# A change to a kernel

A Trainium2 kernel in raw Bass for eight cores. Each change is traced through the code before it is run; then its result is given, and at the end why.

## The inputs

From the reference program:

~~~python
kernel_name = 'mk_seq_postln_d1_jaxref_1024_d42590'
def setup_inputs(seed: int = 0):
    np.random.seed(seed)
    _w = jnp.asarray
    def _L0_attn_setup():
        import jax, jax.numpy as jnp
        import numpy as np
        NUM_HEADS = 16
        NEG = -1000000000.0
        def _split_heads(t, h):
            *lead, s, hd = t.shape
            return jnp.swapaxes(t.reshape(*lead, s, h, hd // h), -3, -2)
        key = jax.random.key(seed)
        ks = jax.random.split(key, 5)
        B, S, D = (4, 2048, 1024)
        scale = 1.0 / np.sqrt(D)
        return {'x': jax.random.normal(ks[0], (B, S, D), dtype=jnp.float32), 'WQ': jax.random.normal(ks[1], (D, D), dtype=jnp.float32) * scale, 'WK': jax.random.normal(ks[2], (D, D), dtype=jnp.float32) * scale, 'WV': jax.random.normal(ks[3], (D, D), dtype=jnp.float32) * scale, 'WO': jax.random.normal(ks[4], (D, D), dtype=jnp.float32) * scale}
    _L0_attn_in = _L0_attn_setup()
    def _L0_ffn_setup():
        import jax, jax.numpy as jnp
        import numpy as np
        EPS_RMS = 1e-06
        EPS_ACT = 1e-05
        def simple_rms_norm(x):
            ms = jnp.mean(jnp.square(x), axis=-1, keepdims=True)
            return x * jax.lax.rsqrt(ms + EPS_RMS)
        def activation_quant(x):
            absmax = jnp.max(jnp.abs(jax.lax.stop_gradient(x)), axis=-1, keepdims=True)
            scale = 127.0 / jnp.clip(absmax, EPS_ACT, None)
            q = jnp.clip(jnp.round(x * scale), -128.0, 127.0) / scale
            return x + jax.lax.stop_gradient(q - x)
        key = jax.random.key(seed)
        k1, k2, k3 = jax.random.split(key, 3)
        B, S, D_IN, D_OUT = (8, 8192, 1024, 1024)
        x = jax.random.normal(k1, (B, S, D_IN), dtype=jnp.float32)
        w_int8 = jax.random.randint(k2, (D_OUT, D_IN), -128, 128, dtype=jnp.int32)
        weight_scale = jnp.float32(127.0 / 0.06)
        bias = jax.random.normal(k3, (D_OUT,), dtype=jnp.float32) * 0.01
        return {'x': x, 'w_int8': w_int8, 'weight_scale': weight_scale, 'bias': bias}
    _L0_ffn_in = _L0_ffn_setup()
    _d = {
        "L0_attn_x": _L0_attn_in["x"],
        "L0_attn_WQ": _L0_attn_in["WQ"],
        "L0_attn_WK": _L0_attn_in["WK"],
        "L0_attn_WV": _L0_attn_in["WV"],
        "L0_attn_WO": _L0_attn_in["WO"],
        "L0_ffn_w_int8": _L0_ffn_in["w_int8"],
        "L0_ffn_weight_scale": _L0_ffn_in["weight_scale"],
        "L0_ffn_bias": _L0_ffn_in["bias"],
    }
    _x0 = _d["L0_attn_x"]
    _d["L0_attn_x"] = jax.random.normal(jax.random.fold_in(jax.random.key(seed), 1), (16, 2048, 1024), dtype=_x0.dtype)
    del _x0
    return _d
~~~

## The kernel

This version passes the check below. Parts that the changes do not touch are left out, as marked.

~~~python
import numpy as np
from contextlib import ExitStack
import concourse.bass as bass
import concourse.mybir as mybir
from concourse.bass_utils import run_bass_kernel_spmd
F32 = mybir.dt.float32
F16 = mybir.dt.float16
BF16 = mybir.dt.bfloat16
I32 = mybir.dt.int32
AF = mybir.ActivationFunctionType
ALU = mybir.AluOpType
AX = mybir.AxisListType
NCORE = 8
BPC = 2
S = 2048
D = 1024
EXP_SHIFT = -15.0
RNE = 1536.0
NCH = 8
NZ = 4
VS = 66
BASE = 16512
SIZES = (("wq", 16384), ("wk", 16384), ("wv", 16384), ("wo", 16384),
# ... lines 24 to 27 left out
OFF = {}
# ... lines 29 to 33 left out
class Filler:
    def __init__(self, name, ns, ready, pieces, done):
        self.name = name
        self.ns = ns
        self.ready = ready
        self.pieces = pieces
        self.done = done
def build_nc():
    nc = bass.Bass("TRN2", target_bir_lowering=False)
    x_h = nc.dram_tensor("x", [BPC, S, D], F32, kind="ExternalInput")
    xt_h = nc.dram_tensor("xt", [BPC, D, S], F32, kind="ExternalInput")
    wq_h = nc.dram_tensor("wqt", [D, D], F32, kind="ExternalInput")
    wk_h = nc.dram_tensor("wkt", [D, D], F32, kind="ExternalInput")
    wv_h = nc.dram_tensor("wvt", [D, D], F32, kind="ExternalInput")
    wo_h = nc.dram_tensor("wot", [D, D], F32, kind="ExternalInput")
    w8_h = nc.dram_tensor("w8t", [D, D], I32, kind="ExternalInput")
    ws_h = nc.dram_tensor("wsc", [1, 1], F32, kind="ExternalInput")
    bias_h = nc.dram_tensor("bias", [1, D], F32, kind="ExternalInput")
    y_h = nc.dram_tensor("y", [BPC, S, D], F32, kind="ExternalOutput")
    with ExitStack() as ctx:
        e = ctx.enter_context
        def at(name, shape, dtype, key, skip=0):
            return nc.alloc_sbuf_tensor_at(name, shape, dtype,
                                           offset=OFF[key] + skip)
        WQ = at("WQ", [128, 8192], BF16, "wq")
        WK = at("WK", [128, 8192], BF16, "wk")
        WV = at("WV", [128, 8192], BF16, "wv")
        WO = at("WO", [128, 8192], BF16, "wo")
        W8 = at("W8", [128, 8192], BF16, "w8")
        KT = at("KT", [128, 16384], BF16, "kt")
        VX = at("VX", [128, 16 * 16 * VS], BF16, "vx")
        XT0 = at("XT0", [128, 4096], BF16, "vx", 12 * 16 * VS * 2)
        XT1 = at("XT1", [128, 4096], BF16, "xt")
        QO = at("QO", [128, 8192], BF16, "qo")
        PT = at("PT", [128, 4096], BF16, "pt")
        OS = at("OS", [128, 1024], BF16, "os")
        Z = at("Z", [128, NZ * 1024], F32, "z")
        Q16 = at("Q16", [128, 1024], F16, "q16")
        QB = at("QB", [128, 1024], BF16, "q16")
        O6 = at("O6", [128, 1024], BF16, "q16")
        QT8 = at("QT8", [128, 2048], BF16, "qt8")
        BIAS = at("BIAS", [128, 1024], F32, "bias")
        MASK = at("MASK", [128, 128], BF16, "mask")
        IOT = at("IOT", [128, 128], I32, "iot")
        SM = at("SM", [128, 256], F32, "sm")
        EB = SM[:, 160:161]
        WS127 = SM[:, 161:162]
        WSB = SM[:, 162:163]
        NHALF = SM[:, 164:166]
        RINV = SM[:, 168:184]
        ps = e(nc.psum_tensor("ps", [128, 4096], F32))
        sem = {k: e(nc.semaphore("sem_" + k)) for k in
               ("t", "v", "s", "m", "x0a", "x0b", "xt", "xv", "wo", "w8", "cb", "bi")}
        for j in range(4):
            sem["wk%d" % j] = e(nc.semaphore("sem_wk%d" % j))
            sem["wq%d" % j] = e(nc.semaphore("sem_wq%d" % j))
        for j in range(2):
            sem["wv%d" % j] = e(nc.semaphore("sem_wv%d" % j))
        for j in range(8):
            sem["ot%d" % j] = e(nc.semaphore("sem_ot%d" % j))
        sem["tr"] = e(nc.semaphore("sem_tr"))
        for j in range(NZ):
            sem["xl%d" % j] = e(nc.semaphore("sem_xl%d" % j))
            sem["ys%d" % j] = e(nc.semaphore("sem_ys%d" % j))
# ... lines 98 to 101 left out
        def emit(engine, fn):
            ops[engine].append(fn)
        def bump(key, n=1):
            count[key] += n
            return (key, count[key])
        def wait(engine, *toks):
            for key, val in toks:
                if known[engine].get(key, 0) >= val:
                    continue
                known[engine][key] = val
                emit(engine, lambda eng, s=sem[key], val=val:
                     eng.wait_ge(s, val))
        def ap(t, off, *dims):
            return bass.AP(t, off, [list(d) for d in dims])
        def wslice(w_h, W, c0, c1, key):
            def f(eng):
                src = ap(w_h, c0, (D, 128), (128 * D, 8), (1, c1 - c0))
                dst = ap(W, c0, (8192, 128), (1024, 8), (1, c1 - c0))
                eng.dma_start(dst, src).then_inc(sem[key], 16)
            emit("g", f)
            return bump(key, 16)
        def xt_load(dst_t, g, k0, k1, key):
            b, qc = g // 4, g % 4
            def f(eng):
                src = ap(xt_h, b * D * S + k0 * 128 * S + qc * 512,
                         (S, 128), (128 * S, k1 - k0), (1, 512))
                dst = ap(dst_t, k0 * 512, (4096, 128), (512, k1 - k0),
                         (1, 512))
                eng.dma_start(dst, src).then_inc(sem[key], 16)
            emit("g", f)
            return bump(key, 16)
        tok_xt = {}
# ... lines 134 to 138 left out
        tok_xt[0] = (x0a, x0b)
# ... lines 140 to 147 left out
        tok_xt[1] = (xt_load(XT1, 1, 0, 8, "xt"),)
        tok_w["o"] = wslice(wo_h, WO, 0, 1024, "wo")
        tok_w["8"] = wslice(w8_h, W8, 0, 1024, "w8")
        def f(eng):
            eng.iota(IOT[:, :], [[1, 128]],
                     channel_multiplier=-1).then_inc(sem["m"], 1)
        emit("g", f)
        tok_iota = bump("m")
        def f(eng):
            eng.dma_start(WSB, ap(ws_h, 0, (0, 128), (1, 1))
                          ).then_inc(sem["cb"], 16)
        emit("y", f)
        tok_cb = bump("cb", 16)
        def f(eng):
            eng.memset(EB, EXP_SHIFT)
            eng.memset(NHALF, -0.5)
            eng.memset(ap(VX, 64, (256 * VS, 128), (VS, 12 * 16), (1, 1)),
                       1.0).then_inc(sem["v"], 1)
# ... lines 166 to 168 left out
        def f(eng):
            eng.tensor_single_scalar(MASK[:, :], IOT[:, :], 0.0, ALU.is_ge)
            eng.tensor_scalar(WS127, WSB, 1.0 / 127.0, None,
                              ALU.mult).then_inc(sem["v"], 1)
        consts_fn = f
        ops["v"], vhead = [], ops["v"]
        st = {"now": 0.0, "debt": 0.0, "evac": 0, "open": None, "dve": 0.0,
              "hold": 0.0}
        timed = []
        bg = []
        def later(ns, fn):
            timed.append((st["now"] + ns, len(timed), fn))
        def spend(ns):
            st["now"] += ns
            while True:
                due = [x for x in timed if x[0] <= st["now"]]
                if not due:
                    break
                x = min(due)
                timed.remove(x)
                x[2]()
            while (bg and st["now"] >= st["hold"]
                   and (st["dve"] <= st["now"] or len(bg) > 12)):
                cost, fn = bg.pop(0)
                dve_load(cost)
                fn()
        def dve_load(ns):
            st["dve"] = max(st["dve"], st["now"] - 800.0) + ns
        bank_free = {0: (), 1: ()}
        bank_time = {0: -1.0, 1: -1.0}
        main = []
        def bank_of(n):
            return ps[:, 3072 + n * 512:3072 + n * 512 + 512]
        def take(lst):
            for k, fl in enumerate(lst):
                if fl.ready():
                    return lst.pop(k)
            return None
        def open_bank(fl):
            n = min((0, 1), key=lambda k: bank_time[k])
            wait("t", *bank_free[n])
            return [fl, n, list(fl.pieces(n))]
        def issue(cur):
            fl, n, pieces = cur
            ns, fn = pieces.pop(0)
            fn()
            st["now"] += ns
            if not pieces:
                bank_free[n] = (fl.done(n),)
                bank_time[n] = st["now"]
                if cur is st["open"]:
                    st["open"] = None
            spend(0.0)
            return ns
        def step():
            if st["open"] is None:
                fl = take(main)
                if fl is None:
                    return 0.0
                st["open"] = open_bank(fl)
            return issue(st["open"])
        def fill(budget):
            st["debt"] += budget
            while st["debt"] > 200.0:
                ns = step()
                if ns == 0.0:
                    st["debt"] = 0.0
                    break
                st["debt"] -= ns
        def left():
            n = sum(fl.ns for fl in main)
            if st["open"] is not None:
                n += sum(p[0] for p in st["open"][2])
            return n
        def force(name):
            if st["open"] is not None and st["open"][0].name == name:
                while st["open"] is not None:
                    step()
            for fl in main:
                if fl.name == name:
                    main.remove(fl)
                    cur = open_bank(fl)
                    while cur[2]:
                        issue(cur)
                    return
        def eight(n, lhs, rhs, toks):
            out = bank_of(n)
            def piece(p):
                def go():
                    if p == 0:
                        wait("t", *toks())
                    def f(eng):
                        for kk in (2 * p, 2 * p + 1):
                            mm = eng.matmul(out, lhs(kk), rhs(kk),
                                            start=(kk == 0), stop=(kk == 7),
                                            skip_group_check=True)
                        if p == 3:
                            mm.then_inc(sem["t"], 1)
# ... lines 267 to 271 left out
        def t_tok():
            return ("t", count["t"])
        def evac_engine(g):
            qc = g % 4
            st["evac"] += 1
            i = st["evac"]
            if g < 0:
                return "s" if i % 2 else "v"
            if qc == 0:
                return "s"
            if qc == 1:
                return "s" if i % 2 else "v"
            return "v"
        def copy_out(engine, dst, src, key):
            if engine == "s":
                emit("s", lambda eng: eng.copy(dst, src).then_inc(
                    sem["s"], 1))
            else:
                dve_load(750.0)
                emit("v", lambda eng: eng.tensor_copy(dst, src).then_inc(
                    sem["v"], 1))
            return bump(engine)
        tok_q, tok_k, tok_v = {}, {}, {}
        state = {"g": -1}
        in_v = (0, 2, 5)
        def xt_of(g):
            return XT0 if g in in_v else XT1
        def proj_filler(which, g, i):
            W = WQ if which == "q" else WK
            X = xt_of(g)
            def pieces(n):
                return eight(
                    n,
                    lambda kk: W[:, kk * 1024 + i * 128:
                                 kk * 1024 + i * 128 + 128],
                    lambda kk: X[:, kk * 512:kk * 512 + 512],
                    lambda: (tok_w[which, i // 2],) + tok_xt[g])
            def done(n):
                en = evac_engine(state["g"])
                if which == "q":
                    sl = (g * 8 + i) % 16
                    dst = QO[:, sl * 512:sl * 512 + 512]
                else:
                    c0 = i * 2048 + (g % 4) * 512
                    dst = KT[:, c0:c0 + 512]
                wait(en, t_tok())
                tok = copy_out(en, dst, bank_of(n), en)
                (tok_q if which == "q" else tok_k)[g, i] = tok
                proj_left[g] -= 1
                if proj_left[g] == 0:
                    later(2500.0, lambda: next_xt(g, t))
                t = t_tok()
                return tok
            def ready():
                if g not in tok_xt:
                    return False
                if which == "q" and g >= 2:
                    return wo_left.get(g - 2, 8) == 0
                if which == "k" and g == 4:
                    return state["s_done"].get(3, -1) >= i
                return True
            return Filler((which, g, i), 1728.0, ready, pieces, done)
        def v_filler(g, r, dc):
            X = xt_of(g)
            def pieces(n):
                return eight(
                    n,
                    lambda kk: X[:, kk * 512 + r * 128:
                                 kk * 512 + r * 128 + 128],
                    lambda kk: WV[:, kk * 1024 + dc * 512:
                                  kk * 1024 + dc * 512 + 512],
                    lambda: (tok_w["v", dc],) + tok_xt[g])
            def done(n):
                en = evac_engine(state["g"])
                row = (g % 4) * 4 + r
                dst = ap(VX, row * 16 * VS + dc * 8 * VS, (256 * VS, 128),
                         (VS, 8), (1, 64))
                src = ap(ps, 3072 + n * 512, (4096, 128), (64, 8),
                         (1, 64))
                wait(en, t_tok())
                tok = copy_out(en, dst, src, en)
                tok_v[g, r, dc] = tok
                proj_left[g] -= 1
                t = t_tok()
                if proj_left[g] == 0:
                    later(2500.0, lambda: next_xt(g, t))
                return tok
            def ready():
                if g not in tok_xt:
                    return False
                if g == 4:
                    return state["o_done"].get(3, -1) >= dc * 4 + 3
                return True
            return Filler(("v", g, r, dc), 1728.0, ready, pieces, done)
        proj_left = {g: 24 for g in range(NCH)}
        def next_xt(g, t):
            if g in (2, 5):
                wait("v", t)
                emit("v", lambda eng: eng.memset(
                    ap(VX, 12 * 16 * VS + 64, (256 * VS, 128),
                       (VS, 4 * 16), (1, 1)), 1.0).then_inc(sem["v"], 1))
                tok_ones[g // 4] = bump("v")
            nxt = {0: 2, 1: 3, 3: 4, 4: 6, 6: 7}.get(g)
            if nxt is not None:
                wait("g", t)
                tok_xt[nxt] = (xt_load(xt_of(nxt), nxt, 0, 8,
                                       "xv" if nxt in in_v else "xt"),)
        tok_ones = {}
        def xt5_load(t):
            wait("g", t)
            tok_xt[5] = (xt_load(XT0, 5, 0, 8, "xv"),)
        subs = [(g, 0, 4) for g in range(NCH - 1)]
        subs += [(NCH - 1, 0, 2), (NCH - 1, 2, 2)]
        units = []
        for su, (g, q0, nq) in enumerate(subs):
            first_k = 4 * (g % 4) + q0
            for hp in range(8):
                if nq == 4:
                    kinds = ["d0", "d1", "d2"] + list(range(first_k))
                else:
                    kinds = ["e"] + list(range(0, first_k, 2))
                for kd in kinds:
                    units.append((su, hp, kd))
        tok_exp, tok_pv, tok_mask = {}, {}, {}
        tok_oe, tok_ot = {}, {}
        def s_matmuls(u):
            su, hp, kd = units[u]
            g, q0, nq = subs[su]
            k0 = 4 * (g % 4) + q0
# ... lines 401 to 412 left out
        def emit_s(u):
# ... lines 414 to 423 left out
            if u >= 2:
                wait("t", tok_exp[u - 2])
            else:
                wait("t", tok_const)
            sl = (g * 8 + hp) % 16
            def f(eng):
                for k, c0, q0, n in mm:
                    for s_ in range(2):
                        p0 = 64 * s_
                        last = eng.matmul(
                            ps[:, (u % 2) * 1024 + s_ * 512 + c0:
                               (u % 2) * 1024 + s_ * 512 + c0 + n],
                            KT[p0:p0 + 64, hp * 2048 + k * 128:
                               hp * 2048 + k * 128 + 128],
                            QO[p0:p0 + 64, sl * 512 + q0:
                               sl * 512 + q0 + n],
                            start=True, stop=True, skip_group_check=True)
                last.then_inc(sem["t"], 1)
            emit("t", f)
            tok = bump("t")
            if u + 1 == len(units) or units[u + 1][1] != hp:
                state["s_done"][su] = hp
            wait("s", tok)
            if u >= 4:
                wait("s", tok_pv[u - 4])
# ... lines 449 to 466 left out
            if kd in ("d0", "d1", "d2", "e"):
                wait("g", tok_exp[u], tok_consts2[0])
                m0, step_, nb = {"d0": (0, 128, 1), "d1": (0, 128, 2),
                                 "d2": (256, 128, 1), "e": (0, 256, 2)}[kd]
# ... lines 471 to 473 left out
                emit("g", lambda eng: eng.tensor_tensor(
                    blk, blk, msk, ALU.mult).then_inc(sem["m"], 1))
                tok_mask[u] = bump("m")
            spend(100.0 + 216.0)
# ... lines 478 to 496 left out
        def o_place(su, hp):
            nq = subs[su][2]
            if nq == 4:
                return 2048, 512, False
            return 2048 + ((su * 8 + hp) % 2) * 512, nq * 65, True
        def emit_pv(u, items, last_of_unit):
# ... lines 503 to 515 left out
            o_at, o_head, one = o_place(su, hp)
            wait("t", tok_exp[u])
            for k, _, _ in items:
                key = (b * 4 + k // 4, k % 4, hp // 4)
                force(("v",) + key)
                wait("t", tok_v[key])
                if k >= 12:
                    wait("t", tok_ones[b])
            pt0 = (u % 4) * 1024
            items = list(items)
            def f(eng):
                for j, (k, q, c0) in enumerate(items):
                    for s_ in range(2):
                        h = hp * 2 + s_
                        last = eng.matmul(
                            ps[:, o_at + s_ * o_head + q * 65:
                               o_at + s_ * o_head + q * 65 + 65],
                            PT[:, pt0 + s_ * 512 + c0:
                               pt0 + s_ * 512 + c0 + 128],
                            VX[:, (k * 16 + h) * VS:(k * 16 + h) * VS + 65],
                            start=(n0 + j == 0 and not (one and s_)),
                            stop=(n0 + j == total - 1
                                  and not (one and not s_)),
                            skip_group_check=True)
                last.then_inc(sem["t"], 1)
# ... lines 541 to 550 left out
        def o_out(su, hp):
# ... lines 552 to 561 left out
            if su == 0 and i >= 2:
                out, o_row, o0 = ((O6, 1024, (i - 2) * 512) if i < 4 else
                                  (QT8, 2048, (i - 4) * 512))
            r0 = 168 + (i % 2) * 8
            o_at, o_head, _ = o_place(su, hp)
            def f(eng):
                eng.reciprocal(ap(SM, r0, (256, 128), (4, 2), (1, nq)),
                               ap(ps, o_at + 64, (4096, 128), (o_head, 2),
                                  (65, nq)))
                eng.drain()
                eng.tensor_tensor(
                    ap(out, o0, (o_row, 128), (64, 2), (128, nq), (1, 64)),
                    ap(ps, o_at, (4096, 128), (o_head, 2), (65, nq), (1, 64)),
                    ap(SM, r0, (256, 128), (4, 2), (1, nq), (0, 64)),
                    ALU.mult).then_inc(sem["v"], 1)
            emit("v", f)
            dve_load(1100.0)
            tok_oe[su, hp] = bump("v")
            wait("y", tok_oe[su, hp])
            c0 = ((g * 8 + hp) % 16) * 512 + q0 * 128
            key = "ot%d" % (i % 2 if i >= 8 else i)
            emit("y", lambda eng: eng.dma_start_transpose(
                ap(QO, c0, (8192, 128), (128, nq), (1, 128)),
                out[:, o0:o0 + nq * 128]).then_inc(sem[key], 16))
            tok_ot[su, hp] = bump(key, 16)
            if hp == 7:
                later(5500.0, lambda: state["ot_all"].add(su))
        tok_x, tok_store, tok_sm, tok_q16, tok_qt8 = {}, {}, {}, {}, {}
        tok_sm2, tok_out = {}, {}
        tflag = {"qt8": set(), "resid": set()}
        wo_left = {}
        def zt(n, c0=0, c1=1024):
            z0 = (n % NZ) * 1024
            return Z[:, z0 + c0:z0 + c1]
        def sm(n, c0, c1):
            s0 = (n % 4) * 40
            return SM[:, s0 + c0:s0 + c1]
        def rows(t_h, n):
            g, r = n // 4, n % 4
            return ap(t_h, (g // 4) * S * D + ((g % 4) * 512 + r * 128) * D,
                      (D, 128), (1, D))
        def x_load(n):
            if n >= 4 * NCH:
                return
            if n >= NZ:
                wait("y", tok_store[n - NZ])
            key = "xl%d" % (n % NZ)
            emit("y", lambda eng: eng.dma_start(
                zt(n), rows(x_h, n)).then_inc(sem[key], 16))
            tok_x[n] = bump(key, 16)
        def wo_filler(n, dc):
            g, r = n // 4, n % 4
            su = g if g < NCH - 1 else g + r // 2
            def pieces(m):
                return eight(
                    m,
                    lambda kk: QO[:, ((g * 8 + kk) % 16) * 512 + r * 128:
                                  ((g * 8 + kk) % 16) * 512 + r * 128 + 128],
                    lambda kk: WO[:, kk * 1024 + dc * 512:
                                  kk * 1024 + dc * 512 + 512],
                    lambda: (tok_w["o"],) + tuple(tok_ot[su, h]
                                                  for h in range(8)))
            def done(m):
                wo_left[g] = wo_left.get(g, 8) - 1
                wait("v", t_tok(), tok_x[n])
                dve_load(750.0)
                z = zt(n, dc * 512, dc * 512 + 512)
                emit("v", lambda eng: eng.scalar_tensor_tensor(
                    z, bank_of(m), 1.0, z, ALU.mult, ALU.add
                ).then_inc(sem["v"], 1))
                tok = bump("v")
                if dc == 1:
                    z_stats(n)
                return tok
            return Filler(("wo", n, dc), 1728.0,
                          lambda: su in state["ot_all"] and n in tok_x,
                          pieces, done)
        def z_stats(n):
            def col(j):
                return sm(n, j, j + 1)
            def part(j):
                z = zt(n, j * 512, j * 512 + 512)
                def stats(eng):
                    if j == 0:
                        eng.drain()
                    eng.bn_stats(sm(n, 16 + 6 * j, 22 + 6 * j), z)
                def high(eng):
                    eng.tensor_reduce(col(2 + j), z, AX.X, ALU.max)
                def low(eng):
                    eng.tensor_reduce(col(4 + j), z, AX.X, ALU.min)
                for f in (stats, high, low):
                    bg.append((750.0, lambda f=f: emit("v", f)))
            part(0)
            part(1)
            def f(eng):
                eng.drain()
                eng.bn_aggr(sm(n, 0, 2), sm(n, 16, 28))
                eng.tensor_tensor(col(2), col(2), col(3), ALU.max)
                eng.tensor_tensor(col(4), col(4), col(5), ALU.min)
                eng.drain()
                eng.tensor_scalar(col(30), col(1), 1e-5, None, ALU.add)
                eng.tensor_scalar(col(31), col(1), 1.0 + 1e-6, 1e-11,
                                  ALU.mult, ALU.add)
                eng.tensor_scalar(col(12), col(0), -1.0, None, ALU.mult)
                eng.tensor_scalar(col(8), col(2), col(0), None,
                                  ALU.subtract)
                eng.tensor_scalar(col(4), col(4), col(0), -1.0,
                                  ALU.subtract, ALU.mult)
                eng.drain()
                eng.tensor_tensor(col(9), col(8), col(4),
                                  ALU.max).then_inc(sem["v"], 1)
            def go():
                emit("v", f)
                wait("g", bump("v"))
                emit("g", lambda eng: eng.tensor_tensor(
                    sm(n, 6, 8), sm(n, 30, 32), NHALF, ALU.pow).then_inc(
                        sem["m"], 1))
                tok = bump("m")
                later(1500.0, lambda: bg.insert(0, (1200.0,
                                                    lambda: scales(n, tok))))
            bg.append((1400.0, go))
        def scales(n, tok):
            def col(j):
                return sm(n, j, j + 1)
            wait("v", tok)
            def f(eng):
                eng.tensor_scalar(col(10), col(9), col(7), 1e-5,
                                  ALU.mult, ALU.max)
                eng.drain()
                eng.reciprocal(col(11), col(10))
                eng.tensor_scalar(col(15), col(10), WS127, None, ALU.mult)
                eng.drain()
                eng.tensor_scalar(col(13), col(11), col(7), 127.0,
                                  ALU.mult, ALU.mult)
                eng.drain()
                eng.tensor_scalar(col(14), col(13), col(12), RNE,
                                  ALU.mult, ALU.add).then_inc(sem["v"], 1)
            emit("v", f)
            tok_sm[n] = bump("v")
            later(1500.0, lambda: quant(n))
        def quant(n):
            if n and n - 1 not in tok_qt8:
                later(300.0, lambda: quant(n))
                return
            wait("s", tok_sm[n])
            if n:
                wait("s", tok_qt8[n - 1])
            emit("s", lambda eng: eng.activation(
                Q16[:, :], zt(n), AF.Identity, bias=sm(n, 14, 15),
                scale=sm(n, 13, 14)).then_inc(sem["s"], 1))
            tok_q16[n] = bump("s")
            def integers():
                wait("v", tok_q16[n])
                emit("v", lambda eng: eng.tensor_scalar(
                    QB[:, :], Q16[:, :], -RNE, None, ALU.add).then_inc(
                        sem["v"], 1))
                turn(n, bump("v"))
            later(2200.0, lambda: bg.insert(0, (400.0, integers)))
            def resid(j):
                wait("v", tok_q16[n], tok_bias)
                z = zt(n, j * 512, j * 512 + 512)
                emit("v", lambda eng: eng.scalar_tensor_tensor(
                    z, z, sm(n, 6, 7), BIAS[:, j * 512:j * 512 + 512],
                    ALU.mult, ALU.add))
                if j == 1:
                    tflag["resid"].add(n)
            def queue_resid():
                bg.append((750.0, lambda: resid(0)))
                bg.append((750.0, lambda: resid(1)))
            later(2500.0, queue_resid)
        def turn(n, tok):
            if n >= 2 and n - 2 not in tok_ffn:
                later(300.0, lambda: turn(n, tok))
                return
            wait("y", tok)
            if n >= 2:
                wait("y", tok_ffn[n - 2])
            t0 = (n % 2) * 1024
            emit("y", lambda eng: eng.dma_start_transpose(
                ap(QT8, t0, (2048, 128), (128, 8), (1, 128)),
                QB[:, :]).then_inc(sem["tr"], 16))
            tok_qt8[n] = bump("tr", 16)
            later(4000.0, lambda: tflag["qt8"].add(n))
        tok_ffn = {}
        def ffn_filler(n, dc):
            def pieces(m):
                return eight(
                    m,
                    lambda kk: QT8[:, (n % 2) * 1024 + kk * 128:
                                   (n % 2) * 1024 + kk * 128 + 128],
                    lambda kk: W8[:, kk * 1024 + dc * 512:
                                  kk * 1024 + dc * 512 + 512],
                    lambda: (tok_w["8"], tok_qt8[n]))
            def done(m):
                if dc == 1:
                    tok_ffn[n] = t_tok()
                wait("v", t_tok(), tok_sm[n])
                dve_load(800.0)
                z = zt(n, dc * 512, dc * 512 + 512)
                def f(eng):
                    if dc == 0:
                        eng.drain()
                    eng.scalar_tensor_tensor(
                        z, bank_of(m), sm(n, 15, 16), z, ALU.mult, ALU.add
                    ).then_inc(sem["v"], 1)
                emit("v", f)
                tok = bump("v")
                if dc == 1:
                    y_stats(n)
                return tok
            return Filler(("ffn", n, dc), 1728.0,
                          lambda: n in tflag["qt8"] and n in tflag["resid"],
                          pieces, done)
        def y_stats(n):
            def part(j):
                def f(eng):
                    if j == 0:
                        eng.drain()
                    eng.bn_stats(sm(n, 16 + 6 * j, 22 + 6 * j),
                                 zt(n, j * 512, j * 512 + 512))
                bg.append((750.0, lambda: emit("v", f)))
            part(0)
            part(1)
            def f(eng):
                eng.drain()
                eng.bn_aggr(sm(n, 28, 30), sm(n, 16, 28))
                eng.drain()
                eng.tensor_scalar(sm(n, 30, 31), sm(n, 29, 30), 1e-5, None,
                                  ALU.add).then_inc(sem["v"], 1)
            def go():
                emit("v", f)
                on_act = state["g"] % 4 <= 1
                wait("g", bump("v"))
                def power(eng):
                    i = eng.tensor_tensor(sm(n, 31, 32), sm(n, 30, 31),
                                          SM[:, 164:165], ALU.pow)
                    if on_act:
                        eng.drain()
                        i = eng.tensor_scalar(
                            sm(n, 32, 33), sm(n, 28, 29), sm(n, 31, 32),
                            -1.0, ALU.mult, ALU.mult)
                    i.then_inc(sem["m"], 1)
                emit("g", power)
                tok_sm2[n] = bump("m")
                later(1800.0, lambda: out(n, on_act))
            bg.append((700.0, go))
        def out(n, on_act):
            if on_act:
                wait("s", tok_sm2[n])
                emit("s", lambda eng: eng.activation(
                    zt(n), zt(n), AF.Identity, bias=sm(n, 32, 33),
                    scale=sm(n, 31, 32)).then_inc(sem["s"], 1))
                store(n, bump("s"))
            else:
                def go():
                    wait("v", tok_sm2[n])
                    emit("v", lambda eng: eng.tensor_scalar(
                        zt(n), zt(n), sm(n, 28, 29), sm(n, 31, 32),
                        ALU.subtract, ALU.mult).then_inc(sem["v"], 1))
                    store(n, bump("v"))
                bg.append((900.0, go))
        def store(n, tok):
            wait("y", tok)
            key = "ys%d" % (n % NZ)
            emit("y", lambda eng: eng.dma_start(
                rows(y_h, n), zt(n)).then_inc(sem[key], 16))
            tok_store[n] = bump(key, 16)
            later(4000.0, lambda: x_load(n + NZ))
        state["s_done"], state["o_done"] = {}, {}
        state["ot_all"] = set()
        tok_consts2 = [None]
        ops["v"] = vhead
        emit("v", consts_fn)
        tok_consts2[0] = bump("v")
        for i in range(8):
            main.append(proj_filler("k", 0, i))
            main.append(proj_filler("q", 0, i))
        for dc in range(2):
            for r in range(4):
                main.append(v_filler(0, r, dc))
        while main or st["open"]:
            step()
# ... lines 844 to 850 left out
        def chunk_list(g):
            P = [4 * (g - 1) + r for r in range(4)]
            wo = [[wo_filler(n, dc) for dc in range(2)] for n in P] \
                if g else [[]] * 4
            ff = [[ffn_filler(n, dc) for dc in range(2)] for n in P] \
                if g else [[]] * 4
            if g + 1 < NCH:
                k = [[proj_filler("k", g + 1, i)] for i in range(8)]
                q = [[proj_filler("q", g + 1, i)] for i in range(8)]
                v = [[v_filler(g + 1, r, dc)] for dc in range(2)
                     for r in range(4)]
            else:
                k = q = v = [[]] * 8
            late = []
            if g == 3:
                order = [wo[0], wo[1], k[0], ff[0], wo[2], k[1],
                         ff[1], wo[3], k[2], q[0], ff[2],
                         q[1], k[3], q[2], ff[3], v[0], v[1], q[3],
                         v[2], v[3]]
                late = [v[4], v[5], v[6], v[7], k[4], q[4], k[5], q[5],
                        k[6], q[6], k[7], q[7]]
            else:
                order = [wo[0], wo[1], k[0], k[1], k[2], k[3], ff[0],
                         wo[2], k[4], k[5], ff[1], k[6], wo[3], k[7],
                         v[0], ff[2], v[1], v[2], v[3], ff[3],
                         v[4], v[5], v[6], v[7], q[0], q[1], q[2], q[3]]
                late = [q[4], q[5], q[6], q[7]]
                if g in (2, 5):
                    order, late = order + late, []
            return sum(order, []), sum(late, [])
        def behind(tiles):
            fl = [wo_filler(n, dc) for n in tiles for dc in range(2)]
            fl += [ffn_filler(n, dc) for n in tiles for dc in range(2)]
            return fl
        carry = []
        pairs = {}
        for p in range(len(units) // 2):
            pairs.setdefault(subs[units[2 * p][0]][0], []).append(p)
        npair = len(units) // 2
        def pv_pair(p, gap, between=None):
            if p < 0:
                gap()
                if between is not None:
                    between()
                gap()
                return
            c, d = 2 * p, 2 * p + 1
            cu, cm = pv_lists(c)
            du, dm = pv_lists(d)
            emit_pv(c, cu, not cm)
            if units[c][:2] != units[d][:2]:
                if cm:
                    wait("t", tok_mask[c])
                    emit_pv(c, cm, True)
                gap()
                if between is not None:
                    between()
                emit_pv(d, du, not dm)
            else:
                gap()
                if between is not None:
                    between()
                emit_pv(d, du, not dm)
                if cm:
                    wait("t", tok_mask[c])
                    emit_pv(c, cm, True)
            if dm:
                wait("t", tok_mask[d])
                emit_pv(d, dm, True)
            gap()
        for g in range(NCH):
            state["g"] = g
            mine, late = chunk_list(g)
            if g == NCH - 1:
                mine += behind([4 * g, 4 * g + 1])
            main.extend(carry)
            main.extend(mine)
            carry = late
            todo = 2 * len(pairs[g])
            gaps = [todo]
            def gap():
                fill(left() / max(1, gaps[0]))
                gaps[0] -= 1
            for p in pairs[g]:
                emit_s(2 * p)
                if g % 4 == 3:
                    pv_pair(p - 1, gap, lambda p=p: emit_s(2 * p + 1))
                else:
                    emit_s(2 * p + 1)
                    pv_pair(p - 1, gap)
        state["g"] = NCH
        def gap():
            fill(1728.0)
        pv_pair(npair - 1, gap)
        main.extend(behind([4 * NCH - 2, 4 * NCH - 1]))
        while main or st["open"] or timed or bg:
            if step() == 0.0:
                spend(100.0)
        for n in range(4 * NCH - NZ, 4 * NCH):
            wait("y", tok_store[n])
        @block.tensor
        def _(eng):
            for fn in ops["t"]:
                fn(eng)
        @block.vector
        def _(eng):
            for fn in ops["v"]:
                fn(eng)
        @block.scalar
        def _(eng):
            for fn in ops["s"]:
                fn(eng)
        @block.gpsimd
        def _(eng):
            for fn in ops["g"]:
                fn(eng)
        @block.sync
        def _(eng):
            for fn in ops["y"]:
                fn(eng)
    return nc
_NC_CACHE = None
def kernel(L0_attn_x, L0_attn_WQ, L0_attn_WK, L0_attn_WV, L0_attn_WO,
# ... lines 974 to 983 left out
    bias = np.asarray(L0_ffn_bias, np.float32).reshape(1, D)
    if _NC_CACHE is None:
        _NC_CACHE = build_nc()
# ... lines 987 to 999 left out
~~~

## The check

Each version is built for the chip and then run in the instruction-level simulator with its race detector on. The run must end, and the outputs must be finite and agree with the reference within bounds. A version can fail by a data race, a semaphore race, a deadlock, NaN or inf, wrong values, a read of memory that it has not written, or a refusal by the build. The simulator fills memory that was never written with NaN and refuses most reads of bytes that still belong to an earlier tile.

## Change 1, to the kernel above

~~~diff
--- before.py
+++ after.py
@@ -205,7 +205,9 @@
                     return lst.pop(k)
             return None
         def open_bank(fl):
-            n = min((0, 1), key=lambda k: bank_time[k])
+            held = st["open"][1] if st["open"] is not None else None
+            n = min((k for k in (0, 1) if k != held),
+                    key=lambda k: bank_time[k])
             wait("t", *bank_free[n])
             return [fl, n, list(fl.pieces(n))]
         def issue(cur):
@@ -323,7 +325,7 @@
                 t = t_tok()
                 return tok
             def ready():
-                if g not in tok_xt:
+                if g not in xt_there:
                     return False
                 if which == "q" and g >= 2:
                     return wo_left.get(g - 2, 8) == 0
@@ -357,13 +359,14 @@
                     later(2500.0, lambda: next_xt(g, t))
                 return tok
             def ready():
-                if g not in tok_xt:
+                if g not in xt_there:
                     return False
                 if g == 4:
                     return state["o_done"].get(3, -1) >= dc * 4 + 3
                 return True
             return Filler(("v", g, r, dc), 1728.0, ready, pieces, done)
         proj_left = {g: 24 for g in range(NCH)}
+        xt_there = {0, 1}
         def next_xt(g, t):
             if g in (2, 5):
                 wait("v", t)
@@ -376,10 +379,12 @@
                 wait("g", t)
                 tok_xt[nxt] = (xt_load(xt_of(nxt), nxt, 0, 8,
                                        "xv" if nxt in in_v else "xt"),)
+                later(12000.0, lambda: xt_there.add(nxt))
         tok_ones = {}
         def xt5_load(t):
             wait("g", t)
             tok_xt[5] = (xt_load(XT0, 5, 0, 8, "xv"),)
+            later(12000.0, lambda: xt_there.add(5))
         subs = [(g, 0, 4) for g in range(NCH - 1)]
         subs += [(NCH - 1, 0, 2), (NCH - 1, 2, 2)]
         units = []
@@ -575,7 +580,7 @@
                     ap(SM, r0, (256, 128), (4, 2), (1, nq), (0, 64)),
                     ALU.mult).then_inc(sem["v"], 1)
             emit("v", f)
-            dve_load(1100.0)
+            dve_load(350.0 + 160.0 * nq)
             tok_oe[su, hp] = bump("v")
             wait("y", tok_oe[su, hp])
             c0 = ((g * 8 + hp) % 16) * 512 + q0 * 128
@@ -585,7 +590,7 @@
                 out[:, o0:o0 + nq * 128]).then_inc(sem[key], 16))
             tok_ot[su, hp] = bump(key, 16)
             if hp == 7:
-                later(5500.0, lambda: state["ot_all"].add(su))
+                later(5500.0 if su < len(subs) - 1 else 3800.0, lambda: state["ot_all"].add(su))
         tok_x, tok_store, tok_sm, tok_q16, tok_qt8 = {}, {}, {}, {}, {}
         tok_sm2, tok_out = {}, {}
         tflag = {"qt8": set(), "resid": set()}
@@ -596,10 +601,10 @@
         def sm(n, c0, c1):
             s0 = (n % 4) * 40
             return SM[:, s0 + c0:s0 + c1]
-        def rows(t_h, n):
+        def rows(t_h, n, c0=0, c1=D):
             g, r = n // 4, n % 4
-            return ap(t_h, (g // 4) * S * D + ((g % 4) * 512 + r * 128) * D,
-                      (D, 128), (1, D))
+            return ap(t_h, (g // 4) * S * D + ((g % 4) * 512 + r * 128) * D
+                      + c0, (D, 128), (1, c1 - c0))
         def x_load(n):
             if n >= 4 * NCH:
                 return
@@ -630,29 +635,27 @@
                     z, bank_of(m), 1.0, z, ALU.mult, ALU.add
                 ).then_inc(sem["v"], 1))
                 tok = bump("v")
+                z_half(n, dc)
                 if dc == 1:
                     z_stats(n)
                 return tok
             return Filler(("wo", n, dc), 1728.0,
                           lambda: su in state["ot_all"] and n in tok_x,
                           pieces, done)
+        def z_half(n, j):
+            z = zt(n, j * 512, j * 512 + 512)
+            def stats(eng):
+                eng.drain()
+                eng.bn_stats(sm(n, 16 + 6 * j, 22 + 6 * j), z)
+            def high(eng):
+                eng.tensor_reduce(sm(n, 2 + j, 3 + j), z, AX.X, ALU.max)
+            def low(eng):
+                eng.tensor_reduce(sm(n, 4 + j, 5 + j), z, AX.X, ALU.min)
+            for f in (stats, high, low):
+                bg.append((690.0, lambda f=f: emit("v", f)))
         def z_stats(n):
             def col(j):
                 return sm(n, j, j + 1)
-            def part(j):
-                z = zt(n, j * 512, j * 512 + 512)
-                def stats(eng):
-                    if j == 0:
-                        eng.drain()
-                    eng.bn_stats(sm(n, 16 + 6 * j, 22 + 6 * j), z)
-                def high(eng):
-                    eng.tensor_reduce(col(2 + j), z, AX.X, ALU.max)
-                def low(eng):
-                    eng.tensor_reduce(col(4 + j), z, AX.X, ALU.min)
-                for f in (stats, high, low):
-                    bg.append((750.0, lambda f=f: emit("v", f)))
-            part(0)
-            part(1)
             def f(eng):
                 eng.drain()
                 eng.bn_aggr(sm(n, 0, 2), sm(n, 16, 28))
@@ -679,7 +682,7 @@
                 tok = bump("m")
                 later(1500.0, lambda: bg.insert(0, (1200.0,
                                                     lambda: scales(n, tok))))
-            bg.append((1400.0, go))
+            bg.append((1200.0, go))
         def scales(n, tok):
             def col(j):
                 return sm(n, j, j + 1)
@@ -703,6 +706,9 @@
             if n and n - 1 not in tok_qt8:
                 later(300.0, lambda: quant(n))
                 return
+            if state["g"] % 4 == 3:
+                bg.insert(0, (1000.0, lambda: quant_v(n)))
+                return
             wait("s", tok_sm[n])
             if n:
                 wait("s", tok_qt8[n - 1])
@@ -710,13 +716,26 @@
                 Q16[:, :], zt(n), AF.Identity, bias=sm(n, 14, 15),
                 scale=sm(n, 13, 14)).then_inc(sem["s"], 1))
             tok_q16[n] = bump("s")
+            quantized(n, 2200.0)
+        def quant_v(n):
+            if n:
+                wait("v", tok_qt8[n - 1])
+            def f(eng):
+                eng.drain()
+                eng.tensor_scalar(
+                    Q16[:, :], zt(n), sm(n, 13, 14), sm(n, 14, 15), ALU.mult,
+                    ALU.add).then_inc(sem["v"], 1)
+            emit("v", f)
+            tok_q16[n] = bump("v")
+            quantized(n, 0.0)
+        def quantized(n, ns):
             def integers():
                 wait("v", tok_q16[n])
                 emit("v", lambda eng: eng.tensor_scalar(
                     QB[:, :], Q16[:, :], -RNE, None, ALU.add).then_inc(
                         sem["v"], 1))
                 turn(n, bump("v"))
-            later(2200.0, lambda: bg.insert(0, (400.0, integers)))
+            later(ns, lambda: bg.insert(0, (400.0, integers)))
             def resid(j):
                 wait("v", tok_q16[n], tok_bias)
                 z = zt(n, j * 512, j * 512 + 512)
@@ -728,7 +747,7 @@
             def queue_resid():
                 bg.append((750.0, lambda: resid(0)))
                 bg.append((750.0, lambda: resid(1)))
-            later(2500.0, queue_resid)
+            later(ns + 300.0, queue_resid)
         def turn(n, tok):
             if n >= 2 and n - 2 not in tok_ffn:
                 later(300.0, lambda: turn(n, tok))
@@ -766,22 +785,20 @@
                     ).then_inc(sem["v"], 1)
                 emit("v", f)
                 tok = bump("v")
+                y_half(n, dc)
                 if dc == 1:
                     y_stats(n)
                 return tok
             return Filler(("ffn", n, dc), 1728.0,
                           lambda: n in tflag["qt8"] and n in tflag["resid"],
                           pieces, done)
+        def y_half(n, j):
+            def f(eng):
+                eng.drain()
+                eng.bn_stats(sm(n, 16 + 6 * j, 22 + 6 * j),
+                             zt(n, j * 512, j * 512 + 512))
+            bg.append((690.0, lambda: emit("v", f)))
         def y_stats(n):
-            def part(j):
-                def f(eng):
-                    if j == 0:
-                        eng.drain()
-                    eng.bn_stats(sm(n, 16 + 6 * j, 22 + 6 * j),
-                                 zt(n, j * 512, j * 512 + 512))
-                bg.append((750.0, lambda: emit("v", f)))
-            part(0)
-            part(1)
             def f(eng):
                 eng.drain()
                 eng.bn_aggr(sm(n, 28, 30), sm(n, 16, 28))
@@ -806,7 +823,21 @@
                 later(1800.0, lambda: out(n, on_act))
             bg.append((700.0, go))
         def out(n, on_act):
-            if on_act:
+            if n == 4 * NCH - 1:
+                wait("s", tok_sm2[n])
+                emit("s", lambda eng: eng.activation(
+                    zt(n, 0, 512), zt(n, 0, 512), AF.Identity,
+                    bias=sm(n, 32, 33), scale=sm(n, 31, 32)).then_inc(
+                        sem["s"], 1))
+                t0 = bump("s")
+                wait("v", tok_sm2[n])
+                emit("v", lambda eng: eng.tensor_scalar(
+                    zt(n, 512, 1024), zt(n, 512, 1024), sm(n, 28, 29),
+                    sm(n, 31, 32), ALU.subtract, ALU.mult).then_inc(
+                        sem["v"], 1))
+                store(n, bump("v"), 512, 1024)
+                store(n, t0, 0, 512)
+            elif on_act:
                 wait("s", tok_sm2[n])
                 emit("s", lambda eng: eng.activation(
                     zt(n), zt(n), AF.Identity, bias=sm(n, 32, 33),
@@ -820,11 +851,11 @@
                         ALU.subtract, ALU.mult).then_inc(sem["v"], 1))
                     store(n, bump("v"))
                 bg.append((900.0, go))
-        def store(n, tok):
+        def store(n, tok, c0=0, c1=1024):
             wait("y", tok)
             key = "ys%d" % (n % NZ)
             emit("y", lambda eng: eng.dma_start(
-                rows(y_h, n), zt(n)).then_inc(sem[key], 16))
+                rows(y_h, n, c0, c1), zt(n, c0, c1)).then_inc(sem[key], 16))
             tok_store[n] = bump(key, 16)
             later(4000.0, lambda: x_load(n + NZ))
         state["s_done"], state["o_done"] = {}, {}
@@ -875,7 +906,12 @@
                          v[0], ff[2], v[1], v[2], v[3], ff[3],
                          v[4], v[5], v[6], v[7], q[0], q[1], q[2], q[3]]
                 late = [q[4], q[5], q[6], q[7]]
-                if g in (2, 5):
+                if g == NCH - 1:
+                    order = [wo[0], wo[1], ff[0], wo[2], ff[1], wo[3],
+                             ff[2], ff[3]]
+                if g == NCH - 2:
+                    order = [wo[0], wo[1], wo[2]] + order[2:7] + order[8:]
+                if g == 2:
                     order, late = order + late, []
             return sum(order, []), sum(late, [])
         def behind(tiles):
@@ -922,14 +958,18 @@
             state["g"] = g
             mine, late = chunk_list(g)
             if g == NCH - 1:
+                mine += carry
+                carry = []
                 mine += behind([4 * g, 4 * g + 1])
             main.extend(carry)
             main.extend(mine)
             carry = late
-            todo = 2 * len(pairs[g])
-            gaps = [todo]
+            gaps = [2 * len(pairs[g])]
             def gap():
-                fill(left() / max(1, gaps[0]))
+                ns = left() / max(1, gaps[0])
+                if g == NCH - 1:
+                    ns = min(ns, 600.0)
+                fill(ns)
                 gaps[0] -= 1
             for p in pairs[g]:
                 emit_s(2 * p)
@@ -942,10 +982,25 @@
         def gap():
             fill(1728.0)
         pv_pair(npair - 1, gap)
-        main.extend(behind([4 * NCH - 2, 4 * NCH - 1]))
+        last_two = behind([4 * NCH - 2, 4 * NCH - 1])
+        main.extend(last_two)
+        idle = [0]
+        def warm():
+            if idle[0] == 0:
+                wait("t", tok_exp[len(units) - 1], tok_exp[len(units) - 2])
+            idle[0] += 1
+            emit("t", lambda eng: eng.matmul(
+                ps[:, 0:512], WO[:, 0:128], WO[:, 0:512], start=True,
+                stop=True, skip_group_check=True))
         while main or st["open"] or timed or bg:
             if step() == 0.0:
-                spend(100.0)
+                most = {8: 8, 4: 38, 2: 44}.get(
+                    sum(fl in last_two for fl in main), 0)
+                if idle[0] < most:
+                    warm()
+                    spend(216.0)
+                else:
+                    spend(100.0)
         for n in range(4 * NCH - NZ, 4 * NCH):
             wait("y", tok_store[n])
         @block.tensor
~~~

### Trace

**Step 1. The hunks in order.**
- `open_bank`: excludes the bank of `st["open"]` (banks 6 and 7).
- Both `ready()`: test `xt_there`, which starts as {0, 1}; `next_xt` and `xt5_load` add to it 12000 ns of model time later.
- `dve_load`, the `ot_all` delay and the costs of `bg` items: model time only.
- `rows`, `store`: take a column range.
- `z_half`, `y_half`: statistics queued per half; sm columns 16-27, 2-5.
- `quant_v`: Q16 written on Vector when `state["g"] % 4 == 3`; `quantized` holds the shared tail.
- `out`: tile 31 split between Scalar and Vector, two stores on `ys3`.
- `chunk_list`, `carry`, `gap`: reordering and a cap of 600.
- `warm`: matmuls into bank 0 in the tail.

**Step 2. Bank choice.** Can a forced filler take the bank that an open filler is accumulating in? `bank_time[n]` changes only on completion. With bank 6 open, the filter leaves only k=1, bank 7, and `wait("t", *bank_free[n])` covers its last evacuation. With nothing open, `held` is None and both banks remain. A forced filler finishes inside `force`, so only two banks are ever in use.

**Step 3. Delayed readiness.** Could a filler read XT before its load? The matmuls still wait on `tok_xt[g]`, so `xt_there` only delays emission. `force` skips `ready`, but finds `tok_xt` set by the load. Chunks 0 and 1 are in the set from the start. `nxt` is local to each call, so the lambda adds the right number. The caller of `xt5_load` is left out.

**Step 4. Overwrites under the new order.** Chunk 5 now carries q[4..7] of g=6. In chunk 6 they stand at the front of `main`; they need `wo_left[4] == 0`, and the wo fillers of g=4 belong to chunk 5. When the 24th projection of g=6 ends, `next_xt(6, t)` runs 2500 ns later, does `wait("g", t)` and loads XT1, so no reader of XT1 for g=6 is overtaken. K and V of g=7 become ready 12000 ns after that, inside chunk 6 with its 88 units, and the last gap takes `left()/1`.

V of g=7 writes VX rows 12-15, the bytes of XT0. The readers there are the projections of g=5; their last four queries are carried into chunk 5. They precede any V of g=7 on the in-order matmul queue, and the copy waits for a later `t_tok()`. The ones column is rewritten by `next_xt(5)`, also in chunk 5, before `tok_ones[1]` is needed in chunk 7.

The g=6 list is [wo0, wo1, wo2], order[2:7] (k0 to k3, ff0), then order[8:]; the dropped index 7 is wo[2], so nothing is lost or doubled. In g=7, k, q and v are empty, and `mine += carry` keeps q[4..7] of g=7. The forcing in emit_s is partly left out. The query slots 8-15 were those of g=5, whose wo fillers are in chunk 6. Fillers that the 600 cap leaves over are drained by the final `while`.

**Step 5. Half statistics of z.** Does `z_half(n, 0)` read before the wo result is written? It starts with `eng.drain()` on the engine that wrote z. While it waits in `bg`, `done` for dc=1 writes columns 512-1023 only. FIFO order in `bg` is half 0, half 1, `go`; `bn_aggr` comes after another drain. Columns 2, 4 and 16-21 of slot n%4 belonged to tile n-4; `tok_x[n]` follows `tok_store[n-4]`, which follows the last use of that slot's columns. That order holds for n=4 and n=31.

**Step 6. Half statistics of y.** `y_half(n, 0)` writes sm 16-21 after the z `bn_aggr` read them, since ffn needs `qt8`, quant and scales. The ffn for dc=1 has no drain, but dc=0 comes first in the list and its drain follows both `resid` instructions, because readiness needs `tflag["resid"]`. `y_half(n, 1)` drains before reading.

**Step 7. `quant_v`.** It applies in states 3 and 7. The missing `wait("s", tok_sm[n])` is a question: columns 13 and 14 are now produced and read on Vector, and `eng.drain()` lies between. z was last written on Vector too, before that drain. Q16 shares bytes with QB: `wait("v", tok_qt8[n - 1])` demands that the transpose of QB has landed, and that transpose waited for the integers of n-1, so a Scalar write of tile n-1 is ordered as well. While quant_v(n) sits in `bg`, tile n+1 retries, since n is not in `tok_qt8`.

`integers` waits for `tok_q16[n]`, now a Vector token already issued, so no self-block. `resid` waits for it too before overwriting z. For the next Scalar quant, `tok_qt8` and `tok_sm` order everything. Operands are legal: two fp32 [P,1] scalars, fp32 in, fp16 out, all SBUF. The values lie near 1536, where fp16 has spacing 1; the extra fp32 rounding of the product is far below half a unit except at near ties. The wrong-value suspicion ends there.

**Step 8. Tile 31.** Scalar reads `sm(n, 32, 33)`, which is written only if `on_act`. wo for tile 31 needs su 8 in `ot_all`, added after the last PV, so `state["g"]` is 8 and 8 % 4 = 0: the column is written. Both engines wait for `tok_sm2[31]`, which follows the Vector statistics. The halves 0-511 and 512-1023 are disjoint. The first store waits for the Vector token, the second for `t0`. DRAM offset c0 and width 512 match on both sides.

Two DMAs share `ys3`. The Trainium skill's page "DMA: Bandwidth & Descriptors" warns that an intermediate count can mix two DMAs in flight. Eight tiles use slot 3: seven stores give 112, tile 31 takes it to 144. `tok_store[31]` is 144, the total, and 128 is never waited for. `x_load(35)` returns at once.

**Step 9. Warm matmuls.** They write `ps[:, 0:512]`, bank 0, which held scores of an even unit. The page "PSUM — Partial Sum Buffer" says two engines in one bank and quadrant collide, reads included. The first `warm` waits for the exps of the last two units, and the exps run in order before them; no score is emitted later. PV sums sit at 2048 and above, fillers at 3072 and above. WO was loaded and `tok_w["o"]` was waited for by earlier wo fillers. `step() == 0.0` means no bank is open. All use `start=True` in bank 0, in program order, and carry no increment, so `count["t"]` stays exact.

`most` is at most 44 and `idle` is cumulative, so the loop ends; `spend` advances time in both branches.

**Step 10. Deadlock.** Every new wait names a token already bumped when the wait is emitted, including Vector on `tr` and Tensor on exp tokens. Following emission order, each queue can always advance. The time-based retries end because `spend` continues in the last loop.

**Step 11. Weighing.** No fault was found in the printed lines. The riskiest new access is the Vector write of Q16 over the bytes of QB, closed by `wait("v", tok_qt8[n - 1])` and the drain; next are the warm writes to bank 0, closed by the wait on the last two exp tokens. Left-out parts of emit_s and emit_pv leave a small doubt. The forecast is a pass.

Verdict before the run: it passes the check (chance of passing: 87 in 100).

### Result

The version passed the check. It also gave the right result on a Trainium2 chip.

## Why change 1 passed

A near version failed with a data race:

~~~text
RaceCondition: Single-core race (core 0)
READ(SM_63) without proper synchronization with prior op WRITE(SM_63) which is DVE instruction #447, but this READ is only synchronized with DVE instructions through #446.
Prior Instruction I-10534 : DVE TensorScalarPtr out=[dt.float32@SM_63_set+94:[[256, 128], [1, 1]]] in=[dt.float32@SM_63_set+93:[[256, 128], [1, 1]], dt.float32@SM_63_set+92:[[256, 128], [1, 1]], 1536] op0=AluOpType.mult reverse0=False op1=AluOpType.add reverse1=False apply_transpose=False is_tensor_scalar_addr=False is_scalar_tensor_tensor=False is_tensor_tensor_scan=False negate_second_output=False  update:S[sem_v]++1
[cut]
~~~

From that version to this one:

~~~diff
--- before.py
+++ after.py
@@ -206,5 +206,7 @@
             return None
         def open_bank(fl):
-            n = min((0, 1), key=lambda k: bank_time[k])
+            held = st["open"][1] if st["open"] is not None else None
+            n = min((k for k in (0, 1) if k != held),
+                    key=lambda k: bank_time[k])
             wait("t", *bank_free[n])
             return [fl, n, list(fl.pieces(n))]
@@ -719,7 +721,10 @@
             if n:
                 wait("v", tok_qt8[n - 1])
-            emit("v", lambda eng: eng.tensor_scalar(
-                Q16[:, :], zt(n), sm(n, 13, 14), sm(n, 14, 15), ALU.mult,
-                ALU.add).then_inc(sem["v"], 1))
+            def f(eng):
+                eng.drain()
+                eng.tensor_scalar(
+                    Q16[:, :], zt(n), sm(n, 13, 14), sm(n, 14, 15), ALU.mult,
+                    ALU.add).then_inc(sem["v"], 1)
+            emit("v", f)
             tok_q16[n] = bump("v")
             quantized(n, 0.0)
~~~

The easiest place to break is `quant_v`. `scales` writes `col(14)` as its last Vector instruction, and `quant_v` reads `sm(n, 14, 15)` on the same engine. The Scalar path has `wait("s", tok_sm[n])`; `quant_v` has no such wait, and `wait("v", tok_qt8[n - 1])` covers the previous tile's transpose and what that transpose waited for, which need not include the `scales` of tile n. The line that keeps it right is the `eng.drain()` ahead of `eng.tensor_scalar`.

The near version lacks that drain. Its message names a write of SM+94 from +93 and +92 with 1536. Slots are 40 columns wide, so these are columns 14, 13 and 12 of slot 2: the last line of `scales`, with `RNE`. The reader is not named, but in the printed code column 14 is read only by the Scalar activation in `quant`, which waits for `tok_sm[n]`, and by the Q16 `tensor_scalar` in `quant_v`. That leaves the latter, synchronized only through #446 while the write is #447.

The deciding rule is in the VectorE page and the message: issue order does not make a same-engine read after write safe, and a `[P,1]` scalar operand can be read stale. The PSUM page says a drain instruction waits until the engine is fully idle.

The `open_bank` hunk repairs another hazard: a forced filler could choose the bank of the open one, whose `bank_time` may be the older. This message does not show it.

The trace in hindsight. The forecast was right. Step 7 decided it: it asked about the missing `wait("s", tok_sm[n])` and closed it with `eng.drain()`. Step 2 closed the bank choice with the `held` filter. Recounted: 8 × 11 = 88 units in chunk 6; 112 + 32 = 144 on `ys3`; warm matmuls capped at 44. Step 11 ranked the Q16 bytes above the scalar columns, though the near run failed on the columns. Steps 3 and 4 leaned on left-out lines for the caller of `xt5_load` and the forcing in `emit_s`; the pass settles those doubts for this schedule.

To carry over. When an operation moves from another engine onto the one that produces its `[P,1]` scalar operands, the cross-engine wait goes with it; check that a drain or semaphore wait stands between the last scalar write and the new read.
